# A change to a kernel

A Trainium2 kernel in raw Bass. Each change is traced through the code before it is run; then its result is given, and at the end why.

## The inputs

From the reference program:

~~~python
kernel_name = 'mk_conv_preact_d1_conv_nhwc128_r4_3df941'
_drawn_inputs = setup_inputs
def setup_inputs(seed: int=0):
    np.random.seed(seed)
    _w = jnp.asarray
    def _rec_inputs():
        import jax
        import jax.numpy as jnp
        _gk = jax.random.key(seed)
        x = -0.0003957 + 1 * jax.random.normal(jax.random.fold_in(_gk, 1), (32, 56, 56, 32), jnp.float32)
        return x
    x = _rec_inputs()
    def _L0_conv_setup():
        import jax, jax.numpy as jnp
        import numpy as np
        M_FILTERS = 5
        key = jax.random.key(seed)
        ks = jax.random.split(key, 5)
        X = jax.random.normal(ks[0], (32, 56, 56, 32), dtype=jnp.float32)
        W = jax.random.normal(ks[1], (3, 3, 32, 32), dtype=jnp.float32) * 0.1
        beta = jax.random.normal(ks[2], (3,), dtype=jnp.float32)
        v = jax.random.normal(ks[3], (3,), dtype=jnp.float32) * 0.1
        bias = jax.random.normal(ks[4], (3,), dtype=jnp.float32) * 0.1
        return {'X': X, 'W': W, 'beta': beta, 'v': v, 'bias': bias, 'stride': 1}
    _L0_conv_all = _L0_conv_setup()
    _L0_conv_in = {k: v for k, v in _L0_conv_all.items() if k in ('W', 'beta', 'v', 'bias')}
    del _L0_conv_all
    return {'x': x, 'L0_conv_W': _L0_conv_in['W'], 'L0_conv_beta': _L0_conv_in['beta'], 'L0_conv_v': _L0_conv_in['v'], 'L0_conv_bias': _L0_conv_in['bias']}
def setup_inputs(seed=0):
    import zlib
    import numpy as np
    out = dict(_drawn_inputs(seed))
    spreads = {}
    factors = {'L0_conv_bias': 34.0}
    for name, (base, spread) in spreads.items():
        noise = np.random.default_rng([zlib.crc32(name.encode()), seed]).standard_normal(out[name].shape)
        drawn = base * np.exp(spread * noise) if base else spread * noise
        out[name] = jnp.asarray(drawn.astype(out[name].dtype))
    for name, factor in factors.items():
        out[name] = (out[name] * factor).astype(out[name].dtype)
    return out
~~~

## The kernel

This version passes the check below. Parts that the changes do not touch are left out, as marked.

~~~python
from contextlib import ExitStack
import concourse.bass as bass
from concourse import mybir
FP32 = mybir.dt.float32
FP16 = mybir.dt.float16
ALU = mybir.AluOpType
ACT = mybir.ActivationFunctionType
AX = mybir.AxisListType
IMAGES, H, W, C = 32, 56, 56, 32
TAPS = 3
N_ACT = 3
M_FIL = 5
PAIRS = IMAGES // 2
ROWS = 2 * H
G = 4
BLOCKS = W // G
POS = BLOCKS * ROWS
HP = H + 2
BANK = 512
HALF_BLOCKS = [range(0, 8), range(8, 14)]
PER_BANK = [4, 3]
LEAD = 4
X_SLOTS, CH_SLOTS, S_SLOTS = 6, 3, 3
WARM = 4
GRID = 2.0 ** 9
LO_SCALE = 2.0 ** 10
W_SCALE = 2.0 ** 10
ROUND = 1.5 * 2.0 ** 23
GN_EPS = 1e-5
GC = C // 2
GP = GC * (M_FIL + 1)
def preact_conv_kernel(nc, x, w, beta, v, bias, out):
    ctx = ExitStack()
    with ctx:
        def sb(name, shape, dt=FP32):
            return ctx.enter_context(nc.sbuf_tensor(name, shape, dt))
        def ps(name, shape):
            return ctx.enter_context(nc.psum_tensor(name, shape, FP32))
        def sem(name):
            return ctx.enter_context(nc.semaphore(name))
# ... lines 41 to 61 left out
        same_ch_row = sb("same_ch_row", [128, C])
        ones = sb("ones", [128, 128])
        eps_col = sb("eps_col", [128, 1])
        params = sb("params", [128, 3, N_ACT])
        beta_bias = sb("beta_bias", [128, N_ACT])
        magn = sb("magn", [128, N_ACT])
        pick = sb("pick", [128, 2, N_ACT])
# ... lines 69 to 73 left out
        filt = sb("filt", [128, TAPS, 2, C, M_FIL + 1])
        gram_prod = sb("gram_prod", [GP, M_FIL + 1, GC])
        w_stat = sb("w_stat", [128, 16])
# ... lines 77 to 81 left out
        gram = sb("gram", [128, M_FIL, M_FIL + 1])
        outer = sb("outer", [128, M_FIL, M_FIL + 1])
        neg_row = sb("neg_row", [128, M_FIL, M_FIL + 1])
        inv = sb("inv", [128, M_FIL])
        size = sb("size", [128, 3])
        w_eff = sb("w_eff", [128, TAPS, 2, C])
        w_mm = sb("w_mm", [128, 3, TAPS, 2, C], FP16)
        w_edge = sb("w_edge", [128, 3, TAPS, 2, C], FP16)
        y_scale = sb("y_scale", [128, 1])
        y_const = sb("y_const", [128, 1])
        x_ps = ps("x_ps", [128, 2, BANK])
        y_ps = ps("y_ps", [128, 2, BANK])
        conv_ps = [ps(f"conv_ps{f}", [128, 2, BANK]) for f in range(2)]
        stat_ps = x_ps[:, 0, 464:464 + 6 * G]
        w_sum_ps = conv_ps[0][:, 0, 0:2]
        gram_ps = conv_ps[0][0:GP, 0, 0:GP]
        solve_ps = conv_ps[0][:, 1, 0:M_FIL * (M_FIL + 1)]
        x_left = [sem(f"x_left{i}") for i in range(X_SLOTS)]
        x_right = [sem(f"x_right{i}") for i in range(X_SLOTS)]
        x_transposed = sem("x_transposed")
        x_copied = sem("x_copied")
        lanes_ready = sem("lanes_ready")
        gathered = sem("gathered")
        moments_ready = sem("moments_ready")
# ... lines 106 to 110 left out
        hi_made, lo_made = sem("hi_made"), sem("lo_made")
# ... lines 112 to 119 left out
        same_ch_ready = sem("same_ch_ready")
# ... lines 121 to 123 left out
        divisor_ready, inverse_ready = sem("divisor_ready"), sem("inverse_ready")
        pool_vec = sem("pool_vec")
        params_loaded = sem("params_loaded")
        bias_loaded = sem("bias_loaded")
        w_loaded = sem("w_loaded")
        consts_ready = sem("consts_ready")
        w_lane_stats = sem("w_lane_stats")
# ... lines 131 to 136 left out
        corners_zero = sem("corners_zero")
        gram_made = sem("gram_made")
        gram_lanes = sem("gram_lanes")
        gram_summed = sem("gram_summed")
        w_ready = sem("w_ready")
        edge_zero, edge_ready = sem("edge_zero"), sem("edge_ready")
        y_scale_ready = sem("y_scale_ready")
# ... lines 144 to 146 left out
        IN_COLS = [slice(0, 32 * C), slice(32 * C, W * C)]
        OUT_COLS = [slice(0, 32 * C), slice(32 * C, W * C)]
        def real(q):
            return 0 <= q < PAIRS
        def half_bank(f):
            return PER_BANK[f] * ROWS
        def load_filter(eng, o):
            eng.dma_start(w_raw[C * o:C * (o + TAPS), :, o, :], w.rearrange("a k i o -> (k i) a o"))\
                .then_inc(w_loaded, 16)
        block = ctx.enter_context(nc.Block())
        @block.sync
        def _(sp):
            def load_x(q, f):
                s = q % X_SLOTS
                loaded = (x_left, x_right)[f][s]
                sp.dma_start(x_nat[s][:, IN_COLS[f]], x_pairs[q][:, IN_COLS[f]]).then_inc(loaded, 16)
                if f == 1:
                    sp.dma_start(x_nat[s][:, W * C:], x_pairs[q][:, 0:C]).then_inc(loaded, 16)
            def store(q, f):
                b = q % 2
                sp.wait_ge(y_added, 2 * q + f + 1)
                if f == 0:
                    sp.dma_start(out_pairs[q][:, C:33 * C], y_nat[b][:, 0:32 * C]).then_inc(y_stored[b], 16)
                else:
                    sp.dma_start(out_pairs[q][:, 33 * C:], y_nat[b][:, 32 * C:55 * C]).then_inc(y_stored[b], 16)
                    sp.dma_start(out_pairs[q][:, 0:C], y_nat[b][:, 55 * C:]).then_inc(y_stored[b], 16)
            def shift(q, part):
                b = q % S_SLOTS
                sp.wait_ge((hi_made, lo_made)[part], q + 1)
                done = (hi_shifted, lo_shifted)[part][b]
                sp.dma_start(s_odd[b][0:64, part], s_even[b][64:128, part]).then_inc(done, 16)
                sp.dma_start(s_odd[b][64:128, part, 0:26], s_even[b][0:64, part, 2:28]).then_inc(done, 16)
                sp.dma_start(s_odd[b][64:128, part, 26:28], s_even[b][0:64, part, 0:2]).then_inc(done, 16)
            load_filter(sp, 0)
            load_x(0, 0)
            load_x(0, 1)
            for q in range(1, X_SLOTS):
                load_x(q, 0)
                load_x(q, 1)
            for p in range(-2, PAIRS):
                if real(p):
                    store(p, 0)
                if real(p + 2):
                    shift(p + 2, 0)
                    shift(p + 2, 1)
                if real(p):
                    store(p, 1)
                    if real(p + X_SLOTS):
                        load_x(p + X_SLOTS, 0)
                        load_x(p + X_SLOTS, 1)
            for b in range(2):
                sp.wait_ge(y_stored[b], 48 * (PAIRS // 2))
        @block.gpsimd
        def _(pool):
# ... lines 201 to 206 left out
            def mark(ins):
                ins.then_inc(pool_vec, 1)
                done["n"] += 1
            def link(ins):
                mark(ins)
                pool.wait_ge(pool_vec, done["n"])
            def order_beta():
                pool.wait_ge(params_loaded, 32)
                mark(nc.gpsimd.tensor_copy(tmp[:, 1, :], params[:, 0, :]))
                mark(ts(tmp[:, 2, :], params[:, 1, :], 0.5, 0.5, ALU.subtract, ALU.mult))
                for n in range(N_ACT):
# ... lines 218 to 229 left out
                link(tt(tmp[:, 7:9, 0:2], src[:, :, 0:1].broadcast_to([128, 2, 2]),
                        pick[:, 0:1, 1:3].broadcast_to([128, 2, 2]), ALU.mult))
                tt(order[:, :, 1:3], tmp[:, 5:7, 0:2], tmp[:, 7:9, 0:2], ALU.add).then_inc(order_ready, 1)
                tt(order[:, :, 0:1], tmp[:, 3:5, 0:1], tmp[:, 3:5, 1:2], ALU.add).then_inc(order_ready, 1)
                pool.wait_ge(order_ready, 2)
                tt(order[:, :, 0:1], order[:, :, 0:1], tmp[:, 3:5, 2:3], ALU.add).then_inc(order_ready, 1)
                pool.wait_ge(order_ready, 3)
            def split_ratios():
# ... lines 238 to 270 left out
            pool.wait_ge(w_signed, M_FIL)
            pool.memset(filt[0:C, :, 1, :, 0:M_FIL], 0.0).then_inc(corners_zero, 1)
            pool.memset(filt[3 * C:4 * C, :, 0, :, 0:M_FIL], 0.0).then_inc(corners_zero, 1)
            pool.wait_ge(corners_zero, 2)
            weigh_low(0)
            pool.wait_ge(lo_weighed, 2)
            pool.wait_ge(w_ready, 3)
            for o in range(2):
                at = slice(64 * o, 64 * (o + 1))
                pool.tensor_copy(w_edge[at, :, :, o, :], w_mm[at, :, :, o, :]).then_inc(edge_ready, 1)
            pool.wait_ge(edge_ready, 2)
            for q in range(1, PAIRS):
                weigh_low(q)
        @block.scalar
        def _(act):
            load_filter(act, 1)
            act.dma_start(params[:, 1, :], v.partition_broadcast(128)).then_inc(params_loaded, 16)
            act.dma_start(params[:, 0, :], beta.partition_broadcast(128)).then_inc(params_loaded, 16)
            act.dma_start(params[:, 2, :], bias.partition_broadcast(128)).then_inc(bias_loaded, 16)
            def copy_in(q, f):
                k = 2 * q + f
                n = half_bank(f)
                at = HALF_BLOCKS[f].start * ROWS
                to = x_ch[q % CH_SLOTS][:].rearrange("p i a h -> p (i a h)")[:, at:at + 2 * n]
                if f == 0 and real(q - CH_SLOTS):
                    act.wait_ge(signed, 6 * (q - CH_SLOTS + 1))
                act.wait_ge(x_transposed, k + 1)
                act.activation(to.rearrange("p (b n) -> p b n", b=2), x_ps[:, :, 0:n],
                               ACT.Copy).then_inc(x_copied, 1)
            def sign(q, n):
                for a in range(2):
                    act.activation(signs[q % 2][:, n, :, a, :], x_ch[q % CH_SLOTS][:, :, a, :], ACT.Sign,
                                   bias=neg_thr[q % 2][:, n, a:a + 1]).then_inc(signed, 1)
            def take_root(q):
                act.wait_ge(moments_ready, 2 * (q + 1))
                act.activation(root[:], moments[q % 2][:, :, 1], ACT.Sqrt, bias=eps_col[:]).then_inc(root_ready, 1)
            def scale_out(p, f):
                k = 2 * p + f
                n = half_bank(f)
                act.wait_ge(conv_done, k + 1)
                if real(p - 1):
                    act.wait_ge(y_transposed, k - 1)
                act.activation(y_ch[f][:].rearrange("p (b n) -> p b n", b=2), conv_ps[f][:, :, 0:n], ACT.Copy,
                               scale=y_scale[:]).then_inc(y_scaled, 1)
            def begin_signs(q):
                act.wait_ge(thr_ready, 3 * (q + 1))
                if real(q - 2):
                    act.wait_ge(hi_made, q - 1)
                    act.wait_ge(lo_weighed, 2 * (q - 1))
                sign(q, 1)
            def sign_filter(m):
                act.wait_ge(w_bias_ready, m + 1)
                act.activation(filt[:, :, :, :, m], w_raw[:], ACT.Sign, bias=w_bias[:, m:m + 1]).then_inc(w_signed, 1)
            def step(p):
                if real(p + 2):
                    sign(p + 2, 2)
                if real(p):
                    scale_out(p, 1)
                if real(p + 2):
                    sign(p + 2, 0)
                if real(p + 3):
                    take_root(p + 3)
                if real(p + LEAD):
                    copy_in(p + LEAD, 0)
                    copy_in(p + LEAD, 1)
                if real(p + 3):
                    begin_signs(p + 3)
                if p == -1:
                    act.wait_ge(y_scale_ready, 1)
                if real(p + 1):
                    scale_out(p + 1, 0)
            act.wait_ge(w_var_ready, 1)
            act.activation(w_stat[:, 5:6], w_stat[:, 4:5], ACT.Sqrt).then_inc(w_root_ready, 1)
            for m in range(3):
                sign_filter(m)
            copy_in(0, 0)
            for m in range(3, M_FIL):
                sign_filter(m)
            copy_in(0, 1)
            act.wait_ge(consts_ready, 1)
            take_root(0)
            copy_in(1, 0)
            copy_in(1, 1)
            begin_signs(0)
            for p in range(-2, PAIRS):
                step(p)
        @block.vector
        def _(dve):
            done = {"n": 0}
            def mark(ins):
                ins.then_inc(vec, 1)
                done["n"] += 1
                return done["n"]
            def settle(n=None):
                dve.wait_ge(vec, done["n"] if n is None else n)
            def link(ins):
                mark(ins)
                settle()
# ... lines 369 to 373 left out
            nc.vector.memset(ones[:], 1.0)
            nc.vector.memset(eps_col[:], GN_EPS).then_inc(consts_ready, 1)
            def masks():
                dve.wait_ge(ident_ready, 1)
                mark(nc.vector.reduce_sum(own_group[:], ident[:].rearrange("p (g c) -> p g c", g=G), axis=AX.X))
                n = mark(nc.vector.reduce_sum(same_ch_row[:], ident[:].rearrange("p (g c) -> p c g", g=G), axis=AX.X))
                col = ident[0:GP, 0:GP].rearrange("p (c m) -> p m c", c=GC)
                mark(nc.vector.reduce_sum(own_filter[:], col[:, 0:M_FIL], axis=AX.X))
                mark(nc.vector.reduce_sum(same_col[:], col.rearrange("p m c -> p c m"), axis=AX.X))
                settle(n)
                nc.vector.tensor_copy(same_ch[:], same_ch_row[:].unsqueeze(1).broadcast_to([128, G, C]))\
                    .then_inc(same_ch_ready, 1)
            def filter_lanes():
                dve.wait_ge(w_loaded, 32)
                link(nc.vector.bn_stats(w_stat[0:96, 6:12], w_raw[0:96, :, 0, :]))
                link(nc.vector.bn_aggr(w_stat[0:96, 0:2], w_stat[0:96, 6:12]))
                link(tt(w_stat[0:96, 2:3], w_stat[0:96, 0:1], w_stat[0:96, 0:1], ALU.mult))
                tt(w_stat[0:96, 1:2], w_stat[0:96, 1:2], w_stat[0:96, 2:3], ALU.add).then_inc(w_lane_stats, 1)
            def filter_var():
                dve.wait_ge(w_summed, 1)
                link(ts(w_stat[:, 12:14], w_sum_ps, 1.0 / 96, None, ALU.mult))
                link(tt(w_stat[:, 3:4], w_stat[:, 12:13], w_stat[:, 12:13], ALU.mult))
                tt(w_stat[:, 4:5], w_stat[:, 13:14], w_stat[:, 3:4], ALU.subtract).then_inc(w_var_ready, 1)
            def filter_bias():
                dve.wait_ge(w_root_ready, 1)
                dve.wait_ge(w_var_ready, 1)
                link(nc.vector.reciprocal(w_stat[:, 14:15], w_stat[:, 5:6]))
                link(tt(w_stat[:, 14:15], w_stat[:, 14:15], w_stat[:, 4:5], ALU.mult))
                link(tt(w_stat[:, 15:16], w_stat[:, 14:15], w_stat[:, 5:6], ALU.add))
                for m in range(M_FIL):
                    u = -1.0 + m * 2.0 / (M_FIL - 1)
                    stt(w_bias[:, m:m + 1], w_stat[:, 15:16], 0.5 * u, w_stat[:, 12:13],
                        ALU.mult, ALU.subtract).then_inc(w_bias_ready, 1)
            def filter_gram():
                dve.wait_ge(gram_made, 1)
                link(tt(gram_prod[:], gram_ps.rearrange("p (c m) -> p m c", c=GC),
                        same_col[:].unsqueeze(1).broadcast_to([GP, M_FIL + 1, GC]), ALU.mult))
                link(nc.vector.reduce_sum(gram_lane[:], gram_prod[:], axis=AX.X))
                tt(gram_spread[:], own_filter[:].unsqueeze(2).broadcast_to([GP, M_FIL, M_FIL + 1]),
                   gram_lane[:].unsqueeze(1).broadcast_to([GP, M_FIL, M_FIL + 1]), ALU.mult).then_inc(gram_lanes, 1)
            def eliminate(m):
                r = M_FIL - 1 - m
                mark(nc.vector.reciprocal(inv[:, m:m + 1], gram[:, m, m:m + 1]))
                if r:
                    mark(tt(outer[:, m + 1:, m + 1:],
                            gram[:, m, m + 1:M_FIL].unsqueeze(2).broadcast_to([128, r, r + 1]),
                            gram[:, m, m + 1:].unsqueeze(1).broadcast_to([128, r, r + 1]), ALU.mult))
                settle()
                if r:
                    mark(stt(gram[:, m + 1:, m + 1:], outer[:, m + 1:, m + 1:], inv[:, m:m + 1],
                             gram[:, m + 1:, m + 1:], ALU.mult, ALU.subtract))
                n = done["n"]
                mark(ts(neg_row[:, m, m + 1:], gram[:, m, m + 1:], inv[:, m:m + 1], -1.0, ALU.mult, ALU.mult))
                settle(n)
            neg_alpha = neg_row[:, :, M_FIL]
            def substitute():
                settle()
                for m in range(M_FIL - 1, 0, -1):
                    link(stt(neg_alpha[:, 0:m], neg_row[:, 0:m, m], neg_alpha[:, m:m + 1], neg_alpha[:, 0:m],
                             ALU.mult, ALU.add))
            def filter_parts():
                neg_w = w_eff[:].rearrange("p a o c -> p (a o c)")
                fl = [filt[:, :, :, :, m].rearrange("p a o c -> p (a o c)") for m in range(M_FIL)]
                dve.wait_ge(corners_zero, 2)
                mark(stt(w_stat[:, 6:11], neg_alpha, -1.0, neg_alpha, ALU.mult, ALU.max))
                link(ts(neg_w, fl[0], neg_alpha[:, 0:1], None, ALU.mult))
                mark(nc.vector.reduce_sum(size[:, 0:1], w_stat[:, 6:11], axis=AX.X))
                link(stt(neg_w, fl[1], neg_alpha[:, 1:2], neg_w, ALU.mult, ALU.add))
                mark(nc.vector.reciprocal(size[:, 1:2], size[:, 0:1]))
                dve.wait_ge(order_ready, 3)
                ts(y_scale[:], size[:, 0:1], order[:, 0, 0:1], 1.0 / W_SCALE, ALU.mult, ALU.mult)\
                    .then_inc(y_scale_ready, 1)
                link(stt(neg_w, fl[2], neg_alpha[:, 2:3], neg_w, ALU.mult, ALU.add))
                mark(ts(size[:, 2:3], size[:, 1:2], -W_SCALE, None, ALU.mult))
                link(stt(neg_w, fl[3], neg_alpha[:, 3:4], neg_w, ALU.mult, ALU.add))
                link(stt(neg_w, fl[4], neg_alpha[:, 4:5], neg_w, ALU.mult, ALU.add))
                wm = [w_mm[:, i].rearrange("p a o c -> p (a o c)") for i in range(3)]
                ts(wm[0], neg_w, size[:, 2:3], None, ALU.mult).then_inc(w_ready, 1)
                dve.wait_ge(w_ready, 1)
                stt(wm[1], neg_w, size[:, 2:3], wm[0], ALU.mult, ALU.subtract).then_inc(w_ready, 1)
                ts(wm[2], wm[0], 1.0 / LO_SCALE, None, ALU.mult).then_inc(w_ready, 1)
                dve.wait_ge(bias_loaded, 16)
                dve.wait_ge(params_loaded, 32)
                mark(tt(beta_bias[:], params[:, 0, :], params[:, 2, :], ALU.mult))
                link(nc.vector.reduce_sum(w_stat[:, 0:1], neg_alpha, axis=AX.X))
                link(nc.vector.reduce_sum(w_stat[:, 1:2], beta_bias[:], axis=AX.X))
                mark(stt(y_const[:], w_stat[:, 0:1], -1.0, w_stat[:, 1:2], ALU.mult, ALU.mult))
            def flat(q, n):
                return signs[q % 2][:, n].rearrange("p i a h -> p (i a h)")
            def rows(t):
                return t[:].rearrange("p (r h) -> p r h", h=H)
            def inner(q, part):
                return s_even[q % S_SLOTS][:, part, :, 1:1 + H]
            def add_x(p, f):
                k = 2 * p + f
                n = PER_BANK[f] * 128
                at = OUT_COLS[f].start
                b = p % 2
                dve.wait_ge(y_transposed, k + 1)
                if f == 0 and real(p - 2):
                    dve.wait_ge(y_stored[b], 48 * (p // 2))
                stt(y_nat[b][:, at:at + 2 * n].rearrange("p (b n) -> p b n", b=2), y_ps[0:ROWS, :, 0:n],
                    y_const[0:ROWS, :],
                    x_nat[p % X_SLOTS][:, C + at:C + at + 2 * n].rearrange("p (b n) -> p b n", b=2),
                    ALU.add, ALU.add).then_inc(y_added, 1)
            def lane_moments(q, f):
                dve.wait_ge(x_copied, 2 * q + f + 1)
                i = HALF_BLOCKS[f]
                for a in range(2):
                    mark(nc.vector.bn_stats(raw_stats[q % 2][:, a, f, :],
                                            x_ch[q % CH_SLOTS][:, i.start:i.stop, a, :]))
            def spread_lanes(q):
                b = q % 2
                settle()
                for a in range(2):
                    mark(nc.vector.bn_aggr(lane_stats[b][:, a, 1:3],
                                           raw_stats[b][:, a].rearrange("p i s -> p (i s)")))
                settle()
                tt(spread_stats[b][:], own_group[:].unsqueeze(2).broadcast_to([128, G, 6]),
                   lane_stats[b][:].rearrange("p a s -> p (a s)").unsqueeze(1).broadcast_to([128, G, 6]),
                   ALU.mult).then_inc(lanes_ready, 1)
            def pair_moments(q):
                dve.wait_ge(gathered, q + 1)
                st = stat_ps.rearrange("p (g a s) -> p g a s", g=G, a=2)
                for a in range(2):
                    nc.vector.bn_aggr(moments[q % 2][:, a, :], st[:, :, a, :]).then_inc(moments_ready, 1)
            def invert_root(q):
                dve.wait_ge(root_ready, q + 1)
                return mark(nc.vector.reciprocal(inv_root[:], root[:]))
            def divide_variance(q, n):
                dve.wait_ge(moments_ready, 2 * (q + 1))
                settle(n)
                return mark(stt(twice_dev[:], moments[q % 2][:, :, 1], GN_EPS, inv_root[:], ALU.add, ALU.mult))
            def add_root(n):
                settle(n)
                return mark(tt(twice_dev[:], twice_dev[:], root[:], ALU.add))
            def make_thresholds(q, n):
                settle(n)
                for m in range(N_ACT):
                    stt(neg_thr[q % 2][:, m, :], twice_dev[:], order[:, 1, m:m + 1], moments[q % 2][:, :, 0],
                        ALU.mult, ALU.subtract).then_inc(thr_ready, 1)
            def thresholds(q):
                make_thresholds(q, add_root(divide_variance(q, invert_root(q))))
            def weigh_high(q):
                dve.wait_ge(signed, 6 * q + 2)
                mark(ts(hi_part[0][:], flat(q, 1), ratio_hi[:, 0:1], None, ALU.mult))
                dve.wait_ge(signed, 6 * q + 4)
                mark(ts(hi_part[1][:], flat(q, 2), ratio_hi[:, 1:2], None, ALU.mult))
            def sum_half(q):
                settle()
                tt(half_hi[:], hi_part[0][:], hi_part[1][:], ALU.add).then_inc(half_made, 1)
            def sum_high(q):
                dve.wait_ge(half_made, q + 1)
                dve.wait_ge(signed, 6 * q + 6)
                if real(q - S_SLOTS):
                    dve.wait_ge(conv_done, 2 * (q - S_SLOTS) + 2)
                tt(inner(q, 0), rows(half_hi), signs[q % 2][:, 0].rearrange("p i a h -> p (i a) h"), ALU.add)\
                    .then_inc(hi_made, 1)
            def sum_low(q):
                dve.wait_ge(lo_weighed, 2 * (q + 1))
                tt(inner(q, 1), rows(lo_part[0]), rows(lo_part[1]), ALU.add).then_inc(lo_made, 1)
            def step(p):
                q, r, t = p + 2, p + 3, p + LEAD
                if real(q):
                    weigh_high(q)
                    sum_half(q)
                if real(p):
                    add_x(p, 0)
                if real(r):
                    pair_moments(r)
                if real(q):
                    sum_high(q)
                if real(r):
                    make_thresholds(r, add_root(divide_variance(r, invert_root(r))))
                if real(p):
                    add_x(p, 1)
                if real(q):
                    sum_low(q)
                if p == -2:
                    filter_parts()
                if real(t):
                    lane_moments(t, 0)
                    lane_moments(t, 1)
                    spread_lanes(t)
            filter_lanes()
            masks()
            filter_var()
            filter_bias()
            lane_moments(0, 0)
            lane_moments(0, 1)
            spread_lanes(0)
            filter_gram()
            pair_moments(0)
            dve.wait_ge(divisor_ready, 1)
            nc.vector.reciprocal(tmp[:, 5, 2:3], tmp[:, 5, 1:2]).then_inc(inverse_ready, 1)
            dve.wait_ge(order_ready, 3)
            thresholds(0)
            dve.wait_ge(gram_summed, 1)
            link(nc.vector.tensor_copy(gram[:], solve_ps.rearrange("p (m n) -> p m n", m=M_FIL)))
            eliminate(0)
            eliminate(1)
            lane_moments(1, 0)
            eliminate(2)
            lane_moments(1, 1)
            spread_lanes(1)
            eliminate(3)
            eliminate(4)
            substitute()
            dve.wait_ge(ratios_ready, 3)
            dve.wait_ge(pads_ready, 2 * S_SLOTS)
            for p in range(-2, PAIRS):
                step(p)
        @block.tensor
        def _(pe):
            def bring_in(q, f):
                k = 2 * q + f
                s = q % X_SLOTS
                if f == 0:
                    pe.wait_ge(x_left[s], 16 * (q // X_SLOTS + 1))
                else:
                    pe.wait_ge(x_right[s], 32 * (q // X_SLOTS + 1))
                if k:
                    pe.wait_ge(x_copied, k)
                for j, i in enumerate(HALF_BLOCKS[f]):
                    at = (j % PER_BANK[f]) * ROWS
                    last = nc.tensor.transpose(x_ps[:, j // PER_BANK[f], at:at + ROWS],
                                               x_nat[s][:, 128 * i:128 * (i + 1)], ident[0:ROWS, 0:ROWS])
                last.then_inc(x_transposed, 1)
            def gather_lanes(q):
                pe.wait_ge(lanes_ready, q + 1)
                if q:
                    pe.wait_ge(moments_ready, 2 * q)
                nc.tensor.matmul(stat_ps, same_ch[:].rearrange("p g c -> p (g c)"),
                                 spread_stats[q % 2][:].rearrange("p g s -> p (g s)"),
                                 start=True, stop=True).then_inc(gathered, 1)
            PRODUCTS = [(0, 0), (0, 1), (1, 2)]
            def convolve(p, f):
                b = p % S_SLOTS
                if f == 0:
                    pe.wait_ge(hi_made, p + 1)
                    pe.wait_ge(hi_shifted[b], 48 * (p // S_SLOTS + 1))
                if real(p - 1):
                    pe.wait_ge(y_scaled, 2 * (p - 1) + f + 1)
                if p == 0 and f == 1:
                    pe.wait_ge(edge_ready, 2)
                for j in range(2):
                    n = PER_BANK[f]
# ... lines 621 to 624 left out
                    for i, (part, kind) in enumerate(PRODUCTS):
                        if f == 0 and j == 0 and part == 1:
                            pe.wait_ge(lo_made, p + 1)
                            pe.wait_ge(lo_shifted[b], 48 * (p // S_SLOTS + 1))
                        if p == 0 and f == 0 and j == 0:
                            pe.wait_ge(w_ready, i + 1)
                        for t in range(TAPS):
# ... lines 632 to 639 left out
                            if at_edge:
                                we = w_edge[:, kind, t].rearrange("p o c -> p (o c)")
                                last = nc.tensor.matmul(high[:, m * ROWS:n * ROWS], we,
                                                        s_odd[b][:, part, r0 + 2 * m:r0 + 2 * n, t:t + H],
                                                        start=False, stop=end)
                last.then_inc(conv_done, 1)
            def bring_out(p, f):
                k = 2 * p + f
                pe.wait_ge(y_scaled, k + 1)
                if k:
                    pe.wait_ge(y_added, k)
                for j in range(len(HALF_BLOCKS[f])):
                    at = (j % PER_BANK[f]) * 128
                    last = nc.tensor.transpose(y_ps[0:ROWS, j // PER_BANK[f], at:at + 128],
                                               y_ch[f][:, j * ROWS:(j + 1) * ROWS], ident[:])
                last.then_inc(y_transposed, 1)
            def step(p):
                if real(p):
                    convolve(p, 1)
                    bring_out(p, 0)
                if p == -1:
                    pe.wait_ge(hi_made, 1)
                    for _ in range(WARM):
                        nc.tensor.matmul(y_ps[:, 1, 0:128], ones[:], ones[:], start=True, stop=True)
                if real(p + LEAD):
                    bring_in(p + LEAD, 0)
                if real(p + 3) and p != -1:
                    gather_lanes(p + 3)
                if real(p + 1):
                    convolve(p + 1, 0)
                if p == -1:
                    gather_lanes(2)
                if real(p):
                    bring_out(p, 1)
                if real(p + LEAD):
                    bring_in(p + LEAD, 1)
            pe.wait_ge(w_lane_stats, 1)
            pe.wait_ge(consts_ready, 1)
            nc.tensor.matmul(w_sum_ps, ones[0:96, :], w_stat[0:96, 0:2], start=True, stop=True)\
                .then_inc(w_summed, 1)
            pe.wait_ge(ident_ready, 1)
            bring_in(0, 0)
            bring_in(0, 1)
            pe.wait_ge(w_signed, M_FIL)
            pe.wait_ge(w_copied, 1)
            pe.wait_ge(w_var_ready, 1)
            for a in range(TAPS):
                for h in range(C // GC):
                    col = slice(GC * h, GC * (h + 1))
                    fc = filt[0:96, a, 0, col, :].rearrange("p c m -> p (c m)")
                    last = nc.tensor.matmul(gram_ps, fc, fc, start=a + h == 0,
                                            stop=(a + 1) * (h + 1) == TAPS * (C // GC))
            last.then_inc(gram_made, 1)
            pe.wait_ge(same_ch_ready, 1)
            bring_in(1, 0)
            gather_lanes(0)
            pe.wait_ge(gram_lanes, 1)
            nc.tensor.matmul(solve_ps, ones[0:GP, :], gram_spread[:].rearrange("p m n -> p (m n)"),
                             start=True, stop=True).then_inc(gram_summed, 1)
            bring_in(1, 1)
            for p in range(-2, PAIRS):
                step(p)
_INS = ["x", "L0_conv_W", "L0_conv_beta", "L0_conv_v", "L0_conv_bias"]
def kernel(**inputs):
    import numpy as np
    import concourse.bacc as bacc
    from concourse.bass_utils import run_bass_kernel_spmd
    nc = bacc.Bacc("TRN2", target_bir_lowering=False, num_devices=1)
    arrays, args = {}, []
    for name in _INS:
        a = np.ascontiguousarray(inputs[name])
        arrays[f"in_{name}"] = a
        args.append(nc.dram_tensor(f"in_{name}", a.shape, mybir.dt.from_np(a.dtype), kind="ExternalInput").ap())
    out = nc.dram_tensor("out_0", inputs["x"].shape, FP32, kind="ExternalOutput").ap()
    preact_conv_kernel(nc, *args, out)
    r = run_bass_kernel_spmd(nc, [arrays], core_ids=[0])
    return r.results[0]["out_0"]
~~~

## The check

Each version is built for the chip and then run in the instruction-level simulator with its race detector on. The run must end, and the outputs must be finite and agree with the reference within bounds. A version can fail by a data race, a semaphore race, a deadlock, NaN or inf, wrong values, a read of memory that it has not written, or a refusal by the build. The simulator fills memory that was never written with NaN and refuses most reads of bytes that still belong to an earlier tile.

## Change 1, to the kernel above

~~~diff
--- before.py
+++ after.py
@@ -19,8 +19,7 @@
 BANK = 512
 HALF_BLOCKS = [range(0, 8), range(8, 14)]
 PER_BANK = [4, 3]
-LEAD = 4
-X_SLOTS, CH_SLOTS, S_SLOTS = 6, 3, 3
+X_SLOTS, CH_SLOTS, S_SLOTS = 7, 4, 3
 WARM = 4
 GRID = 2.0 ** 9
 LO_SCALE = 2.0 ** 10
@@ -62,6 +61,7 @@
         same_ch_row = sb("same_ch_row", [128, C])
         ones = sb("ones", [128, 128])
         eps_col = sb("eps_col", [128, 1])
+        params_row = sb("params_row", [1, 3, N_ACT])
         params = sb("params", [128, 3, N_ACT])
         beta_bias = sb("beta_bias", [128, N_ACT])
         magn = sb("magn", [128, N_ACT])
@@ -84,6 +84,7 @@
         neg_row = sb("neg_row", [128, M_FIL, M_FIL + 1])
         inv = sb("inv", [128, M_FIL])
         size = sb("size", [128, 3])
+        w_parts = sb("w_parts", [128, TAPS * 2 * C, M_FIL])
         w_eff = sb("w_eff", [128, TAPS, 2, C])
         w_mm = sb("w_mm", [128, 3, TAPS, 2, C], FP16)
         w_edge = sb("w_edge", [128, 3, TAPS, 2, C], FP16)
@@ -95,6 +96,7 @@
         stat_ps = x_ps[:, 0, 464:464 + 6 * G]
         w_sum_ps = conv_ps[0][:, 0, 0:2]
         gram_ps = conv_ps[0][0:GP, 0, 0:GP]
+        params_ps = conv_ps[1][:, 0, 0:3 * N_ACT]
         solve_ps = conv_ps[0][:, 1, 0:M_FIL * (M_FIL + 1)]
         x_left = [sem(f"x_left{i}") for i in range(X_SLOTS)]
         x_right = [sem(f"x_right{i}") for i in range(X_SLOTS)]
@@ -124,7 +126,8 @@
         divisor_ready, inverse_ready = sem("divisor_ready"), sem("inverse_ready")
         pool_vec = sem("pool_vec")
         params_loaded = sem("params_loaded")
-        bias_loaded = sem("bias_loaded")
+        params_spread = sem("params_spread")
+        params_ready = sem("params_ready")
         w_loaded = sem("w_loaded")
         consts_ready = sem("consts_ready")
         w_lane_stats = sem("w_lane_stats")
@@ -211,7 +214,7 @@
                 mark(ins)
                 pool.wait_ge(pool_vec, done["n"])
             def order_beta():
-                pool.wait_ge(params_loaded, 32)
+                pool.wait_ge(params_ready, 1)
                 mark(nc.gpsimd.tensor_copy(tmp[:, 1, :], params[:, 0, :]))
                 mark(ts(tmp[:, 2, :], params[:, 1, :], 0.5, 0.5, ALU.subtract, ALU.mult))
                 for n in range(N_ACT):
@@ -284,10 +287,9 @@
         @block.scalar
         def _(act):
             load_filter(act, 1)
-            act.dma_start(params[:, 1, :], v.partition_broadcast(128)).then_inc(params_loaded, 16)
-            act.dma_start(params[:, 0, :], beta.partition_broadcast(128)).then_inc(params_loaded, 16)
-            act.dma_start(params[:, 2, :], bias.partition_broadcast(128)).then_inc(bias_loaded, 16)
-            def copy_in(q, f):
+            for i, t in enumerate((beta, v, bias)):
+                act.dma_start(params_row[:, i, :], t.unsqueeze(0)).then_inc(params_loaded, 16)
+            def copy_in(q, f, ps=x_ps):
                 k = 2 * q + f
                 n = half_bank(f)
                 at = HALF_BLOCKS[f].start * ROWS
@@ -295,7 +297,7 @@
                 if f == 0 and real(q - CH_SLOTS):
                     act.wait_ge(signed, 6 * (q - CH_SLOTS + 1))
                 act.wait_ge(x_transposed, k + 1)
-                act.activation(to.rearrange("p (b n) -> p b n", b=2), x_ps[:, :, 0:n],
+                act.activation(to.rearrange("p (b n) -> p b n", b=2), ps[:, :, 0:n],
                                ACT.Copy).then_inc(x_copied, 1)
             def sign(q, n):
                 for a in range(2):
@@ -330,29 +332,35 @@
                     sign(p + 2, 0)
                 if real(p + 3):
                     take_root(p + 3)
-                if real(p + LEAD):
-                    copy_in(p + LEAD, 0)
-                    copy_in(p + LEAD, 1)
+                if real(p + 5):
+                    copy_in(p + 5, 0)
+                if real(p + 1):
+                    scale_out(p + 1, 0)
+                if real(p + 5):
+                    copy_in(p + 5, 1)
                 if real(p + 3):
                     begin_signs(p + 3)
-                if p == -1:
-                    act.wait_ge(y_scale_ready, 1)
-                if real(p + 1):
-                    scale_out(p + 1, 0)
             act.wait_ge(w_var_ready, 1)
             act.activation(w_stat[:, 5:6], w_stat[:, 4:5], ACT.Sqrt).then_inc(w_root_ready, 1)
-            for m in range(3):
+            for m in range(M_FIL):
                 sign_filter(m)
             copy_in(0, 0)
-            for m in range(3, M_FIL):
-                sign_filter(m)
-            copy_in(0, 1)
+            copy_in(0, 1, y_ps)
+            copy_in(1, 0, conv_ps[1])
             act.wait_ge(consts_ready, 1)
             take_root(0)
-            copy_in(1, 0)
-            copy_in(1, 1)
             begin_signs(0)
-            for p in range(-2, PAIRS):
+            copy_in(1, 1, y_ps)
+            sign(0, 2)
+            sign(0, 0)
+            copy_in(2, 0)
+            copy_in(2, 1, conv_ps[1])
+            take_root(1)
+            begin_signs(1)
+            copy_in(3, 0, y_ps)
+            copy_in(3, 1)
+            act.wait_ge(y_scale_ready, 1)
+            for p in range(-1, PAIRS):
                 step(p)
         @block.vector
         def _(dve):
@@ -411,49 +419,55 @@
                 link(nc.vector.reduce_sum(gram_lane[:], gram_prod[:], axis=AX.X))
                 tt(gram_spread[:], own_filter[:].unsqueeze(2).broadcast_to([GP, M_FIL, M_FIL + 1]),
                    gram_lane[:].unsqueeze(1).broadcast_to([GP, M_FIL, M_FIL + 1]), ALU.mult).then_inc(gram_lanes, 1)
+            def pivot(m):
+                r = M_FIL - 1 - m
+                n = mark(nc.vector.reciprocal(inv[:, m:m + 1], gram[:, m, m:m + 1]))
+                if r:
+                    n = mark(tt(outer[:, m + 1:, m + 1:],
+                                gram[:, m, m + 1:M_FIL].unsqueeze(2).broadcast_to([128, r, r + 1]),
+                                gram[:, m, m + 1:].unsqueeze(1).broadcast_to([128, r, r + 1]), ALU.mult))
+                return n
+            def reduce(m, n):
+                settle(n)
+                if m < M_FIL - 1:
+                    n = mark(stt(gram[:, m + 1:, m + 1:], outer[:, m + 1:, m + 1:], inv[:, m:m + 1],
+                                 gram[:, m + 1:, m + 1:], ALU.mult, ALU.subtract))
+                mark(ts(neg_row[:, m, m + 1:], gram[:, m, m + 1:], inv[:, m:m + 1], -1.0, ALU.mult, ALU.mult))
+                return n
             def eliminate(m):
-                r = M_FIL - 1 - m
-                mark(nc.vector.reciprocal(inv[:, m:m + 1], gram[:, m, m:m + 1]))
-                if r:
-                    mark(tt(outer[:, m + 1:, m + 1:],
-                            gram[:, m, m + 1:M_FIL].unsqueeze(2).broadcast_to([128, r, r + 1]),
-                            gram[:, m, m + 1:].unsqueeze(1).broadcast_to([128, r, r + 1]), ALU.mult))
+                settle(reduce(m, pivot(m)))
+            neg_alpha = neg_row[:, :, M_FIL]
+            def substitute(m):
                 settle()
-                if r:
-                    mark(stt(gram[:, m + 1:, m + 1:], outer[:, m + 1:, m + 1:], inv[:, m:m + 1],
-                             gram[:, m + 1:, m + 1:], ALU.mult, ALU.subtract))
-                n = done["n"]
-                mark(ts(neg_row[:, m, m + 1:], gram[:, m, m + 1:], inv[:, m:m + 1], -1.0, ALU.mult, ALU.mult))
+                mark(stt(neg_alpha[:, 0:m], neg_row[:, 0:m, m], neg_alpha[:, m:m + 1], neg_alpha[:, 0:m],
+                         ALU.mult, ALU.add))
+            def weigh_filters():
+                dve.wait_ge(corners_zero, 2)
+                settle()
+                fl = filt[:].rearrange("p a o c m -> p (a o c) m")[:, :, 0:M_FIL]
+                mark(stt(w_stat[:, 6:11], neg_alpha, -1.0, neg_alpha, ALU.mult, ALU.max))
+                return mark(tt(w_parts[:], fl, neg_alpha.unsqueeze(1).broadcast_to([128, TAPS * 2 * C, M_FIL]),
+                               ALU.mult))
+            def sum_filters(n):
                 settle(n)
-            neg_alpha = neg_row[:, :, M_FIL]
-            def substitute():
-                settle()
-                for m in range(M_FIL - 1, 0, -1):
-                    link(stt(neg_alpha[:, 0:m], neg_row[:, 0:m, m], neg_alpha[:, m:m + 1], neg_alpha[:, 0:m],
-                             ALU.mult, ALU.add))
-            def filter_parts():
-                neg_w = w_eff[:].rearrange("p a o c -> p (a o c)")
-                fl = [filt[:, :, :, :, m].rearrange("p a o c -> p (a o c)") for m in range(M_FIL)]
-                dve.wait_ge(corners_zero, 2)
-                mark(stt(w_stat[:, 6:11], neg_alpha, -1.0, neg_alpha, ALU.mult, ALU.max))
-                link(ts(neg_w, fl[0], neg_alpha[:, 0:1], None, ALU.mult))
                 mark(nc.vector.reduce_sum(size[:, 0:1], w_stat[:, 6:11], axis=AX.X))
-                link(stt(neg_w, fl[1], neg_alpha[:, 1:2], neg_w, ALU.mult, ALU.add))
-                mark(nc.vector.reciprocal(size[:, 1:2], size[:, 0:1]))
+                return mark(nc.vector.reduce_sum(w_eff[:].rearrange("p a o c -> p (a o c)"), w_parts[:], axis=AX.X))
+            def filter_sizes(n):
+                settle(n)
+                link(nc.vector.reciprocal(size[:, 1:2], size[:, 0:1]))
+                n = mark(ts(size[:, 2:3], size[:, 1:2], -W_SCALE, None, ALU.mult))
                 dve.wait_ge(order_ready, 3)
                 ts(y_scale[:], size[:, 0:1], order[:, 0, 0:1], 1.0 / W_SCALE, ALU.mult, ALU.mult)\
                     .then_inc(y_scale_ready, 1)
-                link(stt(neg_w, fl[2], neg_alpha[:, 2:3], neg_w, ALU.mult, ALU.add))
-                mark(ts(size[:, 2:3], size[:, 1:2], -W_SCALE, None, ALU.mult))
-                link(stt(neg_w, fl[3], neg_alpha[:, 3:4], neg_w, ALU.mult, ALU.add))
-                link(stt(neg_w, fl[4], neg_alpha[:, 4:5], neg_w, ALU.mult, ALU.add))
+                settle(n)
+            def split_filters():
+                neg_w = w_eff[:].rearrange("p a o c -> p (a o c)")
                 wm = [w_mm[:, i].rearrange("p a o c -> p (a o c)") for i in range(3)]
                 ts(wm[0], neg_w, size[:, 2:3], None, ALU.mult).then_inc(w_ready, 1)
                 dve.wait_ge(w_ready, 1)
                 stt(wm[1], neg_w, size[:, 2:3], wm[0], ALU.mult, ALU.subtract).then_inc(w_ready, 1)
                 ts(wm[2], wm[0], 1.0 / LO_SCALE, None, ALU.mult).then_inc(w_ready, 1)
-                dve.wait_ge(bias_loaded, 16)
-                dve.wait_ge(params_loaded, 32)
+            def output_const():
                 mark(tt(beta_bias[:], params[:, 0, :], params[:, 2, :], ALU.mult))
                 link(nc.vector.reduce_sum(w_stat[:, 0:1], neg_alpha, axis=AX.X))
                 link(nc.vector.reduce_sum(w_stat[:, 1:2], beta_bias[:], axis=AX.X))
@@ -512,11 +526,10 @@
                 for m in range(N_ACT):
                     stt(neg_thr[q % 2][:, m, :], twice_dev[:], order[:, 1, m:m + 1], moments[q % 2][:, :, 0],
                         ALU.mult, ALU.subtract).then_inc(thr_ready, 1)
-            def thresholds(q):
-                make_thresholds(q, add_root(divide_variance(q, invert_root(q))))
-            def weigh_high(q):
+            def weigh_first(q):
                 dve.wait_ge(signed, 6 * q + 2)
                 mark(ts(hi_part[0][:], flat(q, 1), ratio_hi[:, 0:1], None, ALU.mult))
+            def weigh_second(q):
                 dve.wait_ge(signed, 6 * q + 4)
                 mark(ts(hi_part[1][:], flat(q, 2), ratio_hi[:, 1:2], None, ALU.mult))
             def sum_half(q):
@@ -533,60 +546,93 @@
                 dve.wait_ge(lo_weighed, 2 * (q + 1))
                 tt(inner(q, 1), rows(lo_part[0]), rows(lo_part[1]), ALU.add).then_inc(lo_made, 1)
             def step(p):
-                q, r, t = p + 2, p + 3, p + LEAD
+                q, r, t = p + 2, p + 3, p + 4
                 if real(q):
-                    weigh_high(q)
+                    weigh_first(q)
+                    weigh_second(q)
                     sum_half(q)
                 if real(p):
                     add_x(p, 0)
                 if real(r):
                     pair_moments(r)
+                if real(t):
+                    lane_moments(t, 0)
                 if real(q):
                     sum_high(q)
                 if real(r):
-                    make_thresholds(r, add_root(divide_variance(r, invert_root(r))))
+                    n = invert_root(r)
+                if real(q):
+                    sum_low(q)
+                if real(r):
+                    make_thresholds(r, add_root(divide_variance(r, n)))
                 if real(p):
                     add_x(p, 1)
-                if real(q):
-                    sum_low(q)
-                if p == -2:
-                    filter_parts()
                 if real(t):
-                    lane_moments(t, 0)
                     lane_moments(t, 1)
                     spread_lanes(t)
             filter_lanes()
             masks()
             filter_var()
             filter_bias()
+            dve.wait_ge(params_spread, 1)
+            nc.vector.tensor_copy(params[:].rearrange("p i n -> p (i n)"), params_ps).then_inc(params_ready, 1)
             lane_moments(0, 0)
+            filter_gram()
             lane_moments(0, 1)
             spread_lanes(0)
-            filter_gram()
+            dve.wait_ge(gram_summed, 1)
+            link(nc.vector.tensor_copy(gram[:], solve_ps.rearrange("p (m n) -> p m n", m=M_FIL)))
+            eliminate(0)
             pair_moments(0)
             dve.wait_ge(divisor_ready, 1)
             nc.vector.reciprocal(tmp[:, 5, 2:3], tmp[:, 5, 1:2]).then_inc(inverse_ready, 1)
+            k = pivot(1)
+            n = invert_root(0)
+            k = reduce(1, k)
+            n = divide_variance(0, n)
+            settle(k)
+            k = pivot(2)
+            n = add_root(n)
+            k = reduce(2, k)
             dve.wait_ge(order_ready, 3)
-            thresholds(0)
-            dve.wait_ge(gram_summed, 1)
-            link(nc.vector.tensor_copy(gram[:], solve_ps.rearrange("p (m n) -> p m n", m=M_FIL)))
-            eliminate(0)
-            eliminate(1)
+            make_thresholds(0, n)
             lane_moments(1, 0)
-            eliminate(2)
+            settle(k)
+            k = reduce(3, pivot(3))
             lane_moments(1, 1)
+            settle(k)
+            reduce(4, pivot(4))
             spread_lanes(1)
-            eliminate(3)
-            eliminate(4)
-            substitute()
+            substitute(4)
             dve.wait_ge(ratios_ready, 3)
             dve.wait_ge(pads_ready, 2 * S_SLOTS)
-            for p in range(-2, PAIRS):
+            weigh_first(0)
+            substitute(3)
+            substitute(2)
+            weigh_second(0)
+            sum_half(0)
+            substitute(1)
+            pair_moments(1)
+            sum_high(0)
+            n = invert_root(1)
+            sum_low(0)
+            n = divide_variance(1, n)
+            k = weigh_filters()
+            n = add_root(n)
+            k = sum_filters(k)
+            make_thresholds(1, n)
+            filter_sizes(k)
+            split_filters()
+            lane_moments(2, 0)
+            lane_moments(2, 1)
+            spread_lanes(2)
+            output_const()
+            for p in range(-1, PAIRS):
                 step(p)
         @block.tensor
         def _(pe):
-            def bring_in(q, f):
-                k = 2 * q + f
+            def bring_in(q, f, ps=x_ps, copied=None):
+                k = 2 * q + f if copied is None else copied
                 s = q % X_SLOTS
                 if f == 0:
                     pe.wait_ge(x_left[s], 16 * (q // X_SLOTS + 1))
@@ -596,13 +642,15 @@
                     pe.wait_ge(x_copied, k)
                 for j, i in enumerate(HALF_BLOCKS[f]):
                     at = (j % PER_BANK[f]) * ROWS
-                    last = nc.tensor.transpose(x_ps[:, j // PER_BANK[f], at:at + ROWS],
+                    last = nc.tensor.transpose(ps[:, j // PER_BANK[f], at:at + ROWS],
                                                x_nat[s][:, 128 * i:128 * (i + 1)], ident[0:ROWS, 0:ROWS])
                 last.then_inc(x_transposed, 1)
             def gather_lanes(q):
                 pe.wait_ge(lanes_ready, q + 1)
                 if q:
                     pe.wait_ge(moments_ready, 2 * q)
+                if q > 2:
+                    pe.wait_ge(x_copied, 2 * min(q + 2, PAIRS))
                 nc.tensor.matmul(stat_ps, same_ch[:].rearrange("p g c -> p (g c)"),
                                  spread_stats[q % 2][:].rearrange("p g s -> p (g s)"),
                                  start=True, stop=True).then_inc(gathered, 1)
@@ -657,12 +705,8 @@
                 if real(p):
                     convolve(p, 1)
                     bring_out(p, 0)
-                if p == -1:
-                    pe.wait_ge(hi_made, 1)
-                    for _ in range(WARM):
-                        nc.tensor.matmul(y_ps[:, 1, 0:128], ones[:], ones[:], start=True, stop=True)
-                if real(p + LEAD):
-                    bring_in(p + LEAD, 0)
+                if real(p + 5):
+                    bring_in(p + 5, 0)
                 if real(p + 3) and p != -1:
                     gather_lanes(p + 3)
                 if real(p + 1):
@@ -671,15 +715,18 @@
                     gather_lanes(2)
                 if real(p):
                     bring_out(p, 1)
-                if real(p + LEAD):
-                    bring_in(p + LEAD, 1)
+                if real(p + 5):
+                    bring_in(p + 5, 1)
             pe.wait_ge(w_lane_stats, 1)
             pe.wait_ge(consts_ready, 1)
             nc.tensor.matmul(w_sum_ps, ones[0:96, :], w_stat[0:96, 0:2], start=True, stop=True)\
                 .then_inc(w_summed, 1)
+            pe.wait_ge(params_loaded, 48)
+            nc.tensor.matmul(params_ps, ones[0:1, :], params_row[:].rearrange("p i n -> p (i n)"),
+                             start=True, stop=True).then_inc(params_spread, 1)
             pe.wait_ge(ident_ready, 1)
             bring_in(0, 0)
-            bring_in(0, 1)
+            bring_in(0, 1, y_ps, 0)
             pe.wait_ge(w_signed, M_FIL)
             pe.wait_ge(w_copied, 1)
             pe.wait_ge(w_var_ready, 1)
@@ -690,14 +737,27 @@
                     last = nc.tensor.matmul(gram_ps, fc, fc, start=a + h == 0,
                                             stop=(a + 1) * (h + 1) == TAPS * (C // GC))
             last.then_inc(gram_made, 1)
-            pe.wait_ge(same_ch_ready, 1)
-            bring_in(1, 0)
-            gather_lanes(0)
+            pe.wait_ge(params_ready, 1)
+            bring_in(1, 0, conv_ps[1], 0)
             pe.wait_ge(gram_lanes, 1)
             nc.tensor.matmul(solve_ps, ones[0:GP, :], gram_spread[:].rearrange("p m n -> p (m n)"),
                              start=True, stop=True).then_inc(gram_summed, 1)
-            bring_in(1, 1)
-            for p in range(-2, PAIRS):
+            pe.wait_ge(same_ch_ready, 1)
+            pe.wait_ge(x_copied, 1)
+            gather_lanes(0)
+            bring_in(1, 1, y_ps, 2)
+            pe.wait_ge(moments_ready, 2)
+            bring_in(2, 0, x_ps, 3)
+            bring_in(2, 1, conv_ps[1], 3)
+            pe.wait_ge(x_copied, 5)
+            gather_lanes(1)
+            bring_in(3, 0, y_ps, 5)
+            pe.wait_ge(moments_ready, 4)
+            bring_in(3, 1, x_ps, 6)
+            pe.wait_ge(hi_made, 1)
+            for _ in range(WARM):
+                nc.tensor.matmul(conv_ps[0][:, 1, 0:128], ones[:], ones[:], start=True, stop=True)
+            for p in range(-1, PAIRS):
                 step(p)
 _INS = ["x", "L0_conv_W", "L0_conv_beta", "L0_conv_v", "L0_conv_bias"]
 def kernel(**inputs):
~~~

### Trace

1. The diff in order.
   - `LEAD` goes; `X_SLOTS` 6→7, `CH_SLOTS` 3→4.
   - New `params_row` [1,3,3], `w_parts` [128,192,5] (3840 B), and `params_ps` in conv_ps[1] bank 0, columns 0..8.
   - `bias_loaded` is replaced by `params_spread` and `params_ready`; `order_beta` waits on `params_ready`.
   - Scalar: row DMAs, `copy_in` with a source bank pair, reordered prologue, `step` from p=-1 with lead 5.
   - Vector: elimination split in pieces, `filter_parts` split, reordered prologue and step.
   - Tensor: `bring_in` with `ps` and `copied`, an extra `x_copied` wait in `gather_lanes`, new prologue, warm matmuls moved to conv_ps[0] bank 1.

2. Space. One more x_nat slot is (56·32+32)·4 = 7296 B and one more x_ch slot is 14·2·... = 1568·4 = 6272 B; with w_parts the growth is about 17.5 KiB. Visible per-partition contents: x_nat 7·7296 = 51072; x_ch 4·6272 = 25088; y_nat 2·7168 = 14336; y_ch up to 2·3584 = 7168; signs, if FP16, 2·3·3136 = 18816; s_even and s_odd, if FP16, 6·2·28·58·2 = 38976; hi/lo/half parts about 5·3136 = 15680; filt 3·2·32·6·4 = 4608; w_parts 3840; w_mm and w_edge 2304. The sum is near 185 KiB against about 208. The declarations are left out, so it is not exact, yet it has room.

3. Parameters. Three DMAs give `params_loaded` 48, which PE awaits in full. The matmul has lhsT `ones[0:1,:]` [1,128] and rhs [1,9], output [128,9], legal. Order: params_row index 0=beta, 1=v, 2=bias, matching `params[:, 0]`, `[:, 1]`, `[:, 2]`. Vector copies PSUM→SBUF after `params_spread`, raises `params_ready`. Pool reads after it. Is FP32 matmul with 1.0 exact enough? The kernel already broadcasts sums so. `output_const` reads params on the vector queue that wrote it, with no vector wait on `params_ready`. Is it ordered? The copy increments `params_ready`; the vector itself never waits for that. Transitively: vector waits `order_ready` 3, which Pool raises after waiting `params_ready` 1 and after its own linked ops. That closes it, and the split of `bias_loaded` is covered by 48. `split_ratios` is left out.

4. x_transposed and x_copied counts. PE order: (0,0) x_ps; (0,1) y_ps; (1,0) conv1; (1,1) y_ps after x_copied 2; (2,0) x_ps after 3; (2,1) conv1 after 3; (3,0) y_ps after 5; (3,1) x_ps after 6. Scalar copies in order 0,0; 0,1 y; 1,0 conv1; 1,1 y; 2,0 x; 2,1 conv1; 3,0 y; 3,1 x. Sources match.
   Needed releases: y_ps for (1,1) needs copy 2: given. x_ps for (2,0) needs copy 1: 3 given. conv1 for (2,1) needs copy 3: given. y_ps for (3,0) needs copy 4: 5. x_ps for (3,1) needs copy 5: 6 given.
   `copied`=0 skips the wait for fresh banks; (1,0) into conv1 has `params_ready`, closing params_ps.

5. stat_ps: x_ps bank 0, columns 464..487. Transposes fill columns 0..447. A vector read of stat_ps while PE or scalar touches bank 0 would collide.
   gather_lanes(0): x_copied≥1, so scalar's read of (0,0) is over. Vector pair_moments(0) then reads bank 0; PE's next x_ps write is (2,0) after `moments_ready` 2. Scalar's next x_ps read is copy (2,0), after that transpose. Closed.
   gather_lanes(1): x_copied≥5, copy of (2,0) over. PE then writes y_ps, waits `moments_ready` 4, then (3,1) into x_ps. Closed.
   gather_lanes(2), at p=-1: sequence is bring_in(4,0) with k=8 → x_copied 8, convolve(0,0), gather_lanes(2), which waits `moments_ready` 4 only plus lanes_ready 3; the q>2 wait does not apply. Scalar's copy_in(4,0) reads x_ps bank 0 concurrently with this matmul into bank 0? PE issues transposes (4,0), then x_transposed 9, convolve(0,0), gather_lanes(2).

6. Is scalar's copy of (4,0) ordered before gather_lanes(2)? Scalar at step(-1): sign(1,2), sign(1,0), take_root(2), copy_in(4,0), scale_out(0,0). take_root(2) waits `moments_ready` 6, raised by vector pair_moments(2), which waits `gathered` 3, i.e. gather_lanes(2). So scalar's copy comes after the gather and after the bank's read by vector. Closed for scalar. Then the vector read is before the copy too. PE's next x_ps write is bring_in(4,1) with x_copied≥9, after the copy. Good.

7. gather_lanes(q>2). At p=0: bring_in(5,0) waits x_copied 10; transposes; gather_lanes(3) waits x_copied 2·min(5,16)=10 only, while copy_in(5,0) is number 11. Scalar step(0): take_root(3) waits moments_ready 8, needs gather 3, before copy_in(5,0). So ordered again. Copy_in(4,1) is number 10, ordered by the wait. Vector read closes through take_root. Last: q=15, p=12: min(17,16)=16 → 32, all copies; bring_in absent. q=14, p=11: 32 and bring_in(16) absent; q=13: 30, p=10, bring_in(15,0) waits 30. Good. Deadlock? take_root(3) on scalar comes after copy_in(4,1) of step(-1). Good.

8. Deadlock around slots. copy_in(4,0) waits signed 6·1, all of image 0: scalar's own earlier signs. But x_ch slot is also read by vector bn_stats of q-4: lane_moments(0) preceded thresholds(0), and signs. Closed. raw_stats[q%2] and spread_stats: lane_moments(2) overwrites raw_stats[0] after spread_lanes(0) settled; spread(2) over spread_stats[0] after `gathered` 1. In step(-1) t=3: spread_lanes(3) over slot 1, read by gather_lanes(1), vector waited `gathered` 2 then 3. Moments: pair_moments(2) overwrites moments[0]; readers thresholds(0) on vector, take_root(0) before root_ready 1. Fine.
   lane_moments(t,0) at step p now has t=p+4 before invert_root; its `x_copied` is 2(p+4)+1. Step(-1): needs 7, copy 7 in the prologue. Step 0: needs x_copied 9; scalar step(-1). Step(-1) also needs 8, given.

9. Early scalar cycle. copy_in(1,0) conv1 needs `params_ready`, needed before take_root(0): vector gives it after filter_bias. PE: gram needs w_signed 5, scalar gives first. PE gram waits `w_copied`, unseen writer. Vector filter_gram needs gram_made. pair_moments(0) needs gathered 1, which needs lanes_ready 1, from lane_moments(0,1): x_copied 2. Fine. gram_summed before it: PE does bring_in(1,0), then solve. Fine. Thresholds(0) need order 3: Pool. The vector `reciprocal` on `divisor_ready` precedes, as Pool expects.
   begin_signs(1) on scalar: copy_in(2,1) first, needing x_copied≥3 on PE; bring_in(2,0) needs moments_ready 2. Vector lane_moments(1,1) needs copy 4: scalar after begin_signs(0), thr_ready 3. Good. begin_signs(1) needs thr 6: vector after weigh/sum_high(0) which need signed 2,4,6, done earlier on scalar; sum_low(0) needs Pool lo_weighed 2, and Pool weigh_low(0) follows w_signed 5 and corners. gathered 2 needs x_copied 5; scalar's copy (2,0) precedes take_root(1). Good.
   Slot: `y_scale_ready` from filter_sizes, before copy(3,1)'s consumer; scalar waits after copy (3,1). Vector lane_moments(2) needs x_copied 6, made before. Fine.

10. PSUM reuse of y_ps, conv_ps. conv0 bank 1: solve_ps read before gram copy; warm matmuls write conv0 bank 1 after `hi_made` 1, later than the vector's gram copy. Convolve(0,0) writes it in PE order. conv1 last copied as copy 6; convolve(0,1) at p=0 follows x_copied 8. y_ps last copied as 7; bring_out(0,0) follows too. `w_sum_ps` in conv0 bank 0 read: gram waits w_var_ready, kept. bring_in(0,1) into y_ps and params in conv1 avoid these. gram_ps read by vector in bank 0 of conv0 while solve writes bank 1: separate, and gram_lanes waits.

11. Scalar scale_out(p+1,0) now precedes copy_in(p+5,1). PE step p: bring_in(p+5,0), gather, convolve(p+1,0), bring_out(p,1), bring_in(p+5,1). scale_out(p+1,0) needs conv_done 2(p+1)+1 from convolve(p+1,0), before bring_in(p+5,1). y_ch[0] reuse waits y_transposed k-1. At k=2: 1. At p=0, convolve(1,0) waits hi_made 2 and lo_made 2: vector step(-1). Vector sum_high(1) waits signed 12: sign(1,0) on scalar step(-1) first. But vector in step p waits lane_moments(t,0), copy_in(p+4,0) of scalar step p-1, prior to sum_high. Fine. Vector step p pair_moments(p+3) needs PE gather(p+3), preceded by convolve(p,1), bring_out(p,0), bring_in(p+5,0), whose x_copied 2(p+5) comes from scalar step p-1. add_x(p,0) needs bring_out(p,0), y_scaled 2p+1 in step p-1. bring_out(p,0) waits y_added 2p. No cycle.

12. X slots. load_x(p+7) follows store(p,1), whose y_added 2p+2 covers the last read of x_nat slot by add_x and, before that, transposes. bring_in(7,0) at p=2 needs load issued after store(0,1). Sync at iteration p=0: store(0,0), shift(2), store(0,1), load 7. PE at p=2 fine. Prologue loads 1..6. Semaphore values 16·(q//7+1) suit.
    Is each load in flight single per semaphore? x_right gets two for one wait of 32. Fine.
    s_even reuse: sum_high waits `conv_done`; but shift DMA reads of s_even are before convolve's wait. sum_low slot likewise.

13. Vector hazards. reduce(m,k): settle(k), then stt gram and neg_row; neg_row reads gram row m, written by step m-1, settled. pivot(1) after eliminate(0), settled. `k=reduce(1,k)` returns the gram mark's number; divide_variance settles n; settle(k). reduce(4): returns pivot n. neg_row last mark settled by substitute. substitute(4) settles. weigh_second between is harmless. In sum_filters, settle(k) covers weigh_filters' two marks. filter_sizes(k): k is the reduce_sum w_eff mark, covers size. split_filters reads size[2] after settle(n). wm[1] waits w_ready 1; wm[2] reads wm[0], same. w_stat[:,0:2] in output_const: neg_alpha settled. y_const is marked but not linked; add_x(0,0) at step 0 comes after settles in sum_half. order in w_eff: neg_w = Σ fl·neg_alpha, as before.
    make_thresholds settle(n): add_root's mark; inv_root used by divide settled. In divide_variance(r,n) n is an older mark than sum_low: fine. root overwritten by take_root(q+1) on scalar: needs moments_ready, raised by vector pair_moments(q+1) after add_root(q) settled; at prologue add_root(0) settled in make_thresholds before pair_moments(1). inv_root WAR: settled similarly.
    neg_thr[q%2]: thresholds(2) over slot 0, signs(0) done by signed 6. Slot use for r=p+3: vector awaited signed 6(p+2)+6. Closed.

14. signs[q%2] reuse by begin_signs(2) at p=-1 waits hi_made 1, lo_weighed 2. Sign(1) has no reuse. For image 1's Pool work: lo_part overwrite is in hidden `weigh_low`; Pool's wait for lo_made presumably sits there. Pool needs w_ready 3 before weigh_low(1): vector reaches split_filters without image 1's lo. Good. w_edge ready then.

15. Forecast: no fault found. The riskiest access is the gather into x_ps bank 0 beside scalar's copies; `act.wait_ge(moments_ready, 2 * (q + 1))` before copy_in(p+5,0), with the PE wait on `x_copied`, closes it. Remaining doubt lies in hidden lines and in the bank ordering the detector can see. A pass is expected.

Verdict before the run: it passes the check (chance of passing: 81 in 100).

### Result

The version passed the check. It also gave the right result on a Trainium2 chip.

## Why change 1 passed

A near version failed with a data race:

~~~text
PsumBankConflict: PSUM bank conflict (core 0): PE WRITE(x_ps) and the earlier Activation READ(x_ps) both use PSUM bank 0, partitions 0-31, and nothing orders them: the earlier instruction is Activation instruction #157 and engine PE is only synchronized with Activation instructions through #156.
Prior Instruction I-783 : ACT Activation wait:S[x_transposed]>=32 out=[dt.float32@x_ch3_set+896:[[1568, 128], [1, 672]]] in=[dt.float32@x_ps_set:[[1024, 128], [512, 2], [1, 336]], 0, 1, 0] func=ActivationFunctionType.Copy  update:S[x_copied]++1
[cut]
~~~

From that version to this one:

~~~diff
--- before.py
+++ after.py
@@ -650,4 +650,6 @@
                 if q:
                     pe.wait_ge(moments_ready, 2 * q)
+                if q > 2:
+                    pe.wait_ge(x_copied, 2 * min(q + 2, PAIRS))
                 nc.tensor.matmul(stat_ps, same_ch[:].rearrange("p g c -> p (g c)"),
                                  spread_stats[q % 2][:].rearrange("p g s -> p (g s)"),
~~~

`stat_ps` lies in `x_ps` bank 0, so every `gather_lanes` matmul must be ordered after Activation's earlier copies from that bank. For q = 3 to 13, `bring_in(q + 2, 0)` in the same PE step already waits for `x_copied` 2(q + 2). At q = 14 (p = 11) image 16 does not exist and that wait is gone.

PE's latest proof about Activation is then `bring_out(11, 0)`, which waits for `y_scaled` 23, raised by `scale_out(11, 0)`. Change 1 places `copy_in(15, 1)` directly after that `scale_out`. The message fits: its copy waits for `x_transposed` 32, and PE is synchronized only through #156, the instruction before #157. The part of the message shown does not name the matmul, but after transpose group 32 PE writes `x_ps` only in `gather_lanes(14)` and `gather_lanes(15)`, and the second is covered, as shown below. The added `pe.wait_ge(x_copied, 2 * min(q + 2, PAIRS))` waits for 32, which is that copy.

At q = 15, `convolve(12, 1)` waits for `y_scaled` 24, from a `scale_out` after the copy. In the old kernel both copies preceded `scale_out(p + 1, 0)`, so `bring_out` covered them.

The rule is stated by the message and by the Trainium skill's PSUM page: two engines may not use one bank and quadrant at the same time. The near version on a chip: not run.

The trace in hindsight. The forecast was right. Step 7 decided it: it computes 32 for q = 14 and sees that "bring_in(16) absent", but does not say that the added wait is the sole guard there.

Step 2: "about 17.5 KiB" is 7296 + 6272 + 3840 = 17408 B, 17.0 KiB. "The sum is near 185 KiB" is false too: its listed terms add to 181888 B, 177.6 KiB. Both still leave room.

Step 2 assumed FP16 for left-out declarations, and step 14 guessed at `weigh_low` ("presumably sits there"). The pass settles that the build has room and that the checker finds no race there. The chip's right result is reported separately.

To carry over. When copies out of a PSUM bank move behind the instruction whose semaphore covered them, check the other writers of that bank in the last trips, where a skipped load also removes its wait.
